# A change to a kernel

A Trainium2 kernel in raw Bass for eight cores. Each change is traced through the code before it is run; then its result is given, and at the end why.

## The inputs

The reference program's inputs, by name, type and shape, before any split over the cores:

~~~text
L0_attn_x: float32 [2, 1024, 128]
L0_attn_qkv_w: float32 [128, 384]
L0_attn_qkv_b: float32 [384]
L0_attn_w1w: float32 [128, 64]
L0_attn_w2w: float32 [128, 64]
L0_attn_r1w: float32 [128, 64]
L0_attn_r2w: float32 [128, 64]
L0_attn_memv_w: float32 [128, 128]
L0_attn_memv_b: float32 [128]
L0_attn_memg_w: float32 [128, 16]
L0_attn_memg_b: float32 [16]
L0_attn_mem_scale: float32 [16]
L0_attn_out_w: float32 [128, 128]
L0_attn_out_b: float32 [128]
L0_ffn_Wg: float32 [128, 8]
L0_ffn_W1: float32 [8, 128, 512]
L0_ffn_b1: float32 [8, 512]
L0_ffn_W2: float32 [8, 512, 128]
L0_ffn_b2: float32 [8, 128]
L1_attn_q_w: float32 [128, 128]
L1_attn_q_b: float32 [128]
L1_attn_k_w: float32 [128, 128]
L1_attn_k_b: float32 [128]
L1_attn_v_w: float32 [128, 128]
L1_attn_v_b: float32 [128]
L1_attn_o_w: float32 [128, 128]
L1_attn_o_b: float32 [128]
L1_ffn_ln1_g: float32 [128]
L1_ffn_ln1_b: float32 [128]
L1_ffn_Wqkv: float32 [128, 384]
L1_ffn_bqkv: float32 [384]
L1_ffn_Wo: float32 [128, 128]
L1_ffn_bo: float32 [128]
L1_ffn_ln2_g: float32 [128]
L1_ffn_ln2_b: float32 [128]
L1_ffn_gate_w: float32 [128, 8]
L1_ffn_W1: float32 [8, 128, 512]
L1_ffn_b1: float32 [8, 512]
L1_ffn_W2: float32 [8, 512, 128]
L1_ffn_b2: float32 [8, 128]
L1_ffn_rW1: float32 [128, 512]
L1_ffn_rb1: float32 [512]
L1_ffn_rW2: float32 [512, 128]
L1_ffn_rb2: float32 [128]
L1_ffn_coef_w: float32 [128, 2]
L1_ffn_coef_b: float32 [2]
~~~

## The kernel

This version passes the check below. Parts that the changes do not touch are left out, as marked.

~~~python
from contextlib import ExitStack
import numpy as np
import concourse.bass as bass
from concourse import mybir
ALU = mybir.AluOpType
ACT = mybir.ActivationFunctionType
AX_X = mybir.AxisListType.X
F32 = mybir.dt.float32
BF16 = mybir.dt.bfloat16
F32R = mybir.dt.float32r
P = 128
BATCH, SEQ, DIM = 2, 1024, 128
TB = SEQ // P
NT = BATCH * TB
HEADS, DH = 16, DIM // 16
WIN = 32
PADDED = SEQ + 2 * WIN
SPAN = P + 2 * WIN
WQ = P - 2 * WIN
EXPERTS, FFN = 8, 512
FC = FFN // P
BLK = 512
CORES = 8
SHARES = CORES // BATCH
QT = TB // SHARES
ALL, OWN, QUARTER = range(NT), range(TB), range(TB, TB + QT)
CAPACITY = 2 * 2 * BATCH * SEQ // EXPERTS
PARTS = 3
ROWS = 6 * DH
MAXROW = 32
LOAD_ROWS = ROWS + PARTS
STACK = 96
QUAD = 32
SCALE = float(DH) ** -0.5
EPS = 1e-5
LINE = 6
PHI = LINE * (LINE + 1) // 2
CHUNKS = 3
CH = HEADS * PHI // CHUNKS
DECAY = 0.99
PAIRS = [(0, 1), (0, 2), (0, 3), (1, 2), (1, 3), (2, 3)]
Q_PART = [0, 0, 1, 0, 2, 1]
K_PART = [0, 1, 0, 2, 0, 1]
WARM = 96
GATHER = QUAD
LOGITS1 = EXPERTS + 2
HEAD_ROWS = [range(g * DH + (PARTS if g * DH >= MAXROW else 0), (g + 1) * DH + (PARTS if g * DH >= MAXROW else 0))
             for g in range(6)]
CONST_COLS = {"ident": P, "quarter": SHARES, "rank": EXPERTS, "pair_sum": CHUNKS * HEADS, "gather": GATHER,
              "gather_window": 2 * GATHER}
MASK_COLS = {"ident": P, "before": P, "ones": P, "own_first": P, "foreign_first": P, "later_key": P, "later_query": P,
             "window_keys": SPAN, "window_queries": WQ}
VEC = {"f0_b1": 0, "f1_b1": 32, "rb1": 64, "a0_b": 68, "f1_b": 71, "ln1_g": 74, "ln1_b": 75, "ln2_g": 76,
       "ln2_b": 77, "a1_qb": 78, "a1_kb": 79}
ROW = {"a0_vb": (0, 128), "f1_vb": (128, 128), "a1_vb": (256, 128), "a0_ob": (384, 128), "f1_ob": (512, 128),
       "a1_ob": (640, 128), "memv_b": (768, 128), "memg_b": (896, 16), "mem_scale": (912, 16), "coef_b": (928, 2)}
def quads(tiles):
    return [tiles[at:at + 4] for at in range(0, len(tiles), 4)]
def offsets(cols):
    out, at = {}, 0
    for name, n in cols.items():
        out[name] = (at, n)
        at += n
    return out, at
RING = 3
BANKED = ("max", "rows", "mem_write", "mem_read", "mem_sums")
class Mode:
    def __init__(self, kind):
        self.kind = kind
# ... lines 70 to 106 left out
        self.R, self.S = len(self.steps), 2 * len(self.steps)
# ... lines 108 to 110 left out
        self.before = [sum(self.halves[:s]) for s in range(self.S + 1)]
        self.H = self.before[-1]
    def width(self, r):
        return SEQ // 2 if self.kind == "causal" and r == self.R - 1 else SEQ
    def buffer(self, k, s):
        return (self.S * k + s) % 4
    def schedule(self, with_b, with_a, carry=True):
        at_step = {}
        for hh in range(2):
# ... lines 120 to 151 left out
        for hh in range(2):
# ... lines 153 to 188 left out
    def with_norms(self, events):
        out, due = [], []
        last = max([m for m, e in enumerate(events) if e[0] == "max"], default=-1)
        for m, e in enumerate(events):
            out.append(e)
            if e[0] == "max":
                out += due
                due = []
            elif e[0] == "gather":
                (due if m < last else out).append(("norm",) + e[1:])
        return out + due
# ... lines 200 to 202 left out
    def __init__(self):
        self.w, self.w2 = [0, 0], [0, 0]
def build(nc, d, out):
    co, nconst = offsets(CONST_COLS)
    mo, nmask = offsets(MASK_COLS)
    CAUSAL, FULL, WINDOW, SHARE = (Mode(kind) for kind in ("causal", "full", "window", "quarter"))
    with ExitStack() as ctx:
        def sb(name, shape, dt=F32):
            return ctx.enter_context(nc.sbuf_tensor(name, shape, dt))
        def ps(name, shape):
            return ctx.enter_context(nc.psum_tensor(name, shape, F32))
        def sem(name):
            return ctx.enter_context(nc.semaphore(name))
        q_dram = nc.dram_tensor("q_stack_dram", (BATCH, HEADS, LOAD_ROWS, SEQ), BF16, kind="Internal").ap()
        k_dram = nc.dram_tensor("k_stack_dram", (BATCH, HEADS, LOAD_ROWS, PADDED), BF16, kind="Internal").ap()
        q_heads = q_dram.rearrange("b h r t -> (b h) r t")
        k_heads = k_dram.rearrange("b h r t -> (b h) r t")
        X = sb("X", [P, NT, DIM])
        LX = sb("LX", [P, NT, DIM])
        XN = sb("XN", [P, NT, DIM])
        XT = sb("XT", [P, BATCH, PADDED])
# ... lines 224 to 234 left out
        row = sb("row", [1, 930])
        b2_0 = sb("b2_0", [WARM, DIM])
        b2_1 = sb("b2_1", [WARM, DIM])
        def C(name):
            return const[:, co[name][0]:co[name][0] + co[name][1]]
        def M(name):
            return masks[:, mo[name][0]:mo[name][0] + mo[name][1]]
        def R(name):
            return row[0:1, ROW[name][0]:ROW[name][0] + ROW[name][1]]
        ident, identb = C("ident"), M("ident")
        a0_qkv = sb("a0_qkv", [P, 3 * DIM])
        a0_out = sb("a0_out", [P, DIM])
# ... lines 247 to 273 left out
        memval_rows = memval[0:WARM].rearrange("e t c -> e (t c)")
        coefT = memval_rows[0:EXPERTS + 1, :]
        Qp = [sb(f"Qp_{k}", [P, BATCH, SEQ], BF16) for k in range(PARTS)]
        Kp = [sb(f"Kp_{k}", [P, BATCH, PADDED], BF16) for k in range(PARTS)]
        rest = sb("rest", [P, BLK])
        QS = [[sb(f"QS_{k}_{hh}", [STACK, SEQ], BF16) for hh in range(2)] for k in range(2)]
        KS = [[sb(f"KS_{k}_{hh}", [STACK, PADDED], BF16) for hh in range(2)] for k in range(2)]
        V = sb("V", [P, BATCH * HEADS, TB, DH])
        attention_only = ExitStack()
        VW_all = attention_only.enter_context(nc.sbuf_tensor("VW", [P, 3 * NT * HEADS * LINE], F32))
        AOT = attention_only.enter_context(nc.sbuf_tensor("AOT", [P, NT * P], F32))
        attention_only.close()
        experts_only = ExitStack()
        XS = [experts_only.enter_context(nc.sbuf_tensor(f"XS_{m}", [P, NT * P // BLK, BLK], F32R)) for m in range(2)]
        W1S = [[experts_only.enter_context(nc.sbuf_tensor(f"W1S_{k}_{m}", [P, FFN], F32R)) for m in range(2)] for k in range(2)]
        experts_only.close()
        ctx.enter_context(nc.sbuf_tensor("attention_or_experts", [P, 3 * NT * HEADS * LINE + NT * P], F32))
        VW = VW_all[:, 0:BATCH * HEADS * 2 * TB * DH].rearrange("p (b u d) -> p b u d", b=BATCH * HEADS, u=2 * TB)
        VJ = [sb(f"VJ_{k}", [P, 2, 2 * TB, QUAD]) for k in range(2)]
        PT = [Qp[k][:, :, :].rearrange("p b t -> p (b t)").bitcast(F32) for k in range(PARTS)] + [sb("PT", [P, SEQ])[:, :]]
        OT = [sb(f"OT_{k}", [P, BLK]) for k in range(2)]
        zeros = sb("zeros", [P, QUAD])
        negmax2 = sb("negmax2", [P, 2, TB, 2])
        negmax = sb("negmax", [P, 2, TB])
        negrest = sb("negrest", [P, 2, TB])
        negparts = sb("negparts", [P, 2, TB, PARTS], BF16)
        rden = sb("rden", [P, 4, 2])
        AO = sb("AO", [P, TB, BATCH * HEADS, DH])
        pts = hidden_all[:, :, :, :].rearrange("p k c b -> p (k c b)")\
            .rearrange("p (t g h c) -> p t g h c", t=NT, g=4, h=HEADS)
        n_line = NT * HEADS * LINE
        Lw, Lr, sq = (VW_all[:, k * n_line:(k + 1) * n_line].rearrange("p (t h c) -> p t h c", t=NT, h=HEADS)
                      for k in range(3))
        prod = [sb(f"prod_{k}", [P, NT, HEADS]) for k in range(2)]
        norm = sb("norm", [P, NT, HEADS])
        rnorm = [sb(f"rnorm_{k}", [P, NT, HEADS]) for k in range(2)]
        hid = hidden_all[:, :, :, :].rearrange("p k c b -> p (k c b)")
        n_group = 4 * HEADS * PHI
        phiW, phiR = ([a.rearrange("p (t f) -> p t f", t=4) for a in bufs] for bufs in (
            (XN[:, :, :].rearrange("p t c -> p (t c)")[:, 0:n_group], LX_all[:, 0:n_group], AOT[:, 0:n_group], hid[:, 0:n_group]),
            (hid[:, n_group:2 * n_group], hid[:, 2 * n_group:3 * n_group])))
        decay = sb("decay", [CH, P])
        state = [W1[k][0:CH, 0:CHUNKS * (P + 1)].rearrange("p (c t) -> p c t", c=CHUNKS) for k in range(2)]
        weighted = [W2[k][0:CH, 0:CHUNKS, :] for k in range(2)]
        score_in = sb("score_in", [P, NT, HEADS])
        gates = sb("gates", [P, NT, HEADS])
        row_wide = sb("row_wide", [P, HEADS + 2])
        scale16, coef_b = row_wide[:, 0:HEADS], row_wide[:, HEADS:HEADS + 2]
        gated = sb("gated", [P, NT])
# ... lines 323 to 332 left out
        s_ready, s_free = sem("s_ready"), sem("s_free")
        dve_step, pool_step = sem("dve_step"), sem("pool_step")
        var_ready, std_ready = sem("var_ready"), sem("std_ready")
        xn_ready, xt_ready = sem("xn_ready"), sem("xt_ready")
# ... lines 337 to 348 left out
        vj_ready = sem("vj_ready")
        a_ready, a_free = sem("a_ready"), sem("a_free")
        negmax_ready = sem("negmax_ready")
        negparts_ready, rows_ready = sem("negparts_ready"), sem("rows_ready")
        rows_out = sem("rows_out")
# ... lines 354 to 367 left out
        LOADS = [
# ... lines 369 to 413 left out
        FIRST = 7
        PLAN = [("moe", ALL), ("attn", CAUSAL), ("moe", OWN), ("l1", FULL), ("attn", WINDOW), ("l1", SHARE)]
        ATTN_OF = {
# ... lines 417 to 422 left out
        def tile_cols(t, shift=0):
            at = WIN + t % TB * P + shift
            return XT[:, t // TB, at:at + P]
        def run_jobs(mode, run):
            run(-1, 1, mode.schedule(False, True))
            run(0, 0, mode.schedule(True, True, False))
            for j in range(1, mode.jobs - 1):
                run(j, j % 2, mode.schedule(True, True))
            run(mode.jobs - 1, 1, mode.schedule(True, False))
            run(mode.jobs, 0, mode.schedule(False, False))
        def heads_of(t, mode):
            b = 0 if mode.kind == "quarter" else t // TB
            return AO[:, t % TB, b * HEADS:(b + 1) * HEADS, :]
        def cols_of(tiles):
            at = WIN + tiles[0] % TB * P
            return XT[:, tiles[0] // TB, at:at + len(tiles) * P]
        def tiles_of(a, tiles):
            return a[:, tiles[0]:tiles[-1] + 1]
        projection_items = []
        def parts_of(which, b, at, width):
            off = (WIN if which else 0) + at
            return [p[:, b, off:off + width] for p in (Kp if which else Qp)]
        def pair_products(engine, lines, dst, g):
            line = lines[:, 4 * g:4 * g + 4, :, :].rearrange("p t h c -> p (t h) c")
            out = dst[:, :, :].rearrange("p t (h c) -> p (t h) c", c=PHI)
            at = 0
            for a in range(LINE):
                n = LINE - a
                ins = engine.tensor_tensor(out[:, :, at:at + n], line[:, :, a:LINE],
                                           line[:, :, a:a + 1].broadcast_to([P, 4 * HEADS, n]), ALU.mult)
                at += n
            return ins
        def line_part(engine, link, dst, i1, i2, c, written, prods):
            a, b = PAIRS[c]
            if written and c in (1, 4):
                a, b = b, a
            link(engine.tensor_tensor(prods[0], pts[:, :, i1, :, a], pts[:, :, i2, :, b], ALU.mult))
            link(engine.tensor_tensor(prods[1], pts[:, :, i1, :, b], pts[:, :, i2, :, a], ALU.mult))
            at = LINE - 1 - c if written else c
            link(engine.tensor_tensor(dst[:, :, :, at], prods[0], prods[1], ALU.subtract))
        def scale_lines(engine, dst, which, half):
            ts = slice(half * TB, (half + 1) * TB)
            lines = dst[:, ts, :, :].rearrange("p t h c -> p (t h) c")
            return engine.tensor_tensor(lines, lines, rnorm[which][:, ts, :].rearrange("p t h -> p (t h)").unsqueeze(2)
                                        .broadcast_to([P, TB * HEADS, LINE]), ALU.mult)
        block = ctx.enter_context(nc.Block())
        @block.sync
        def _(sp):
# ... lines 471 to 474 left out
            for dst, src in LOADS[:FIRST]:
                sp.dma_start(dst, src).then_inc(first_loaded, 16)
            for dst, src in LOADS[FIRST:]:
                sp.dma_start(dst, src).then_inc(loaded, 16)
            def experts(layer, tiles):
                w1, w2 = d[f"L{layer}_ffn_W1"], d[f"L{layer}_ffn_W2"]
                nblk = len(quads(tiles))
                for e in range(EXPERTS + layer):
# ... lines 483 to 490 left out
                    if n.w[k]:
                        sp.wait_ge(y_done, n.u + 2 + nblk * max(e - 1, 0))
                    sp.dma_start(W2[k][:, :, :], second.rearrange("(c p) o -> p c o", p=P)).then_inc(w2_in[k], 16)
                    n.w[k] += 1
                n.u += nblk * (EXPERTS + layer)
            def fix_rows():
                sp.wait_ge(set_up, 3)
                n3 = HEADS * PARTS
                for b in range(BATCH):
                    sp.dma_start(q_dram[b, :, MAXROW:MAXROW + PARTS, :], KS[0][1][0:n3, 0:SEQ]).then_inc(fixed_rows, 16)
                    sp.dma_start(k_dram[b, :, MAXROW:MAXROW + PARTS, :], KS[0][0][0:n3, :]).then_inc(fixed_rows, 16)
                sp.wait_ge(fixed_rows, 64)
                sp.wait_ge(set_up, 4)
            def stacks(mode):
                if not n.parts:
                    fix_rows()
                def load(j, k, hh):
                    for dst, src, w in ((QS, q_heads, mode.QW), (KS, k_heads, PADDED)):
                        sp.dma_start(dst[k][hh][0:LOAD_ROWS, 0:w], src[2 * j + hh, :, 0:w]).then_inc(stack_in[k][hh], 16)
                for b in range(mode.batches):
                    for which, (parts, part_of, dst) in enumerate(((Qp, Q_PART, q_dram), (Kp, K_PART, k_dram))):
# ... lines 512 to 547 left out
        def _(pool):
            n = Count()
            def link(ins):
                n.step += 1
                ins.then_inc(pool_step, 1)
                pool.wait_ge(pool_step, n.step)
# ... lines 554 to 580 left out
            def memory():
                pool.wait_ge(pts_ready, NT // 2)
                for c in range(LINE // 2, LINE):
                    line_part(pool, link, Lw, 3, 0, c, True, [p[:, :, :] for p in prod])
                pool.wait_ge(half_written, 1)
                pool.tensor_tensor(sq[:, :, :, :], Lw[:, :, :, :], Lw[:, :, :, :], ALU.mult).then_inc(sq_ready, 1)
                pool.wait_ge(rnorm_ready, 1)
                for half in range(2):
                    ins = scale_lines(pool, Lw, 0, half)
                link(ins)
            def copy_v(mode, j, k):
                if mode.kind == "window":
                    ins = pool.tensor_copy(VJ[k][:, :, :, 0:DH], VW[:, 2 * j:2 * j + 2, :, :])
                else:
                    ins = pool.tensor_copy(VJ[k][:, :, 0:TB, 0:DH], V[:, 2 * j:2 * j + 2, :, :])
                ins.then_inc(vj_ready, 1)
            def run(mode, j, k, events):
# ... lines 598 to 600 left out
                for what, s, prev in events:
                    jj = j - 1 if prev else j
                    if what == "split":
                        pool.wait_ge(negmax_ready, n.rows + 2 * ja + (s + 1))
                        parts = [negparts[:, s, 0:tq, m] for m in range(PARTS)]
                        link(pool.tensor_copy(parts[0], negmax[:, s, 0:tq]))
                        link(pool.tensor_tensor(negrest[:, s, 0:tq], negmax[:, s, 0:tq], parts[0], ALU.subtract))
                        link(pool.tensor_copy(parts[1], negrest[:, s, 0:tq]))
                        pool.tensor_tensor(parts[2], negrest[:, s, 0:tq], parts[1], ALU.subtract).then_inc(negparts_ready, 1)
                    elif what == "gather" and s == 1 and with_a:
                        pool.wait_ge(gathered, n.o + 2 * jj + 2)
                        copy_v(mode, ja, ka)
            def attention(mode):
                n.vp += len(mode.key_tiles) // (2 if mode.kind == "window" else 4)
                pool.wait_ge(v_in_place, n.vp)
                copy_v(mode, 0, 0)
                copy_v(mode, 1, 1)
                def job(j, k, events):
                    if mode is CAUSAL and 0 <= j < NT // 4:
                        pair_products(pool, Lw, phiW[j], j).then_inc(phiw_ready, 1)
                    run(mode, j, k, events)
                run_jobs(mode, job)
                n.rows += 2 * mode.jobs
                n.o += 2 * mode.jobs
# ... lines 625 to 630 left out
        def _(pe):
            n = Count()
            def v_bank():
                k = n.v
                n.v += 1
                pe.wait_ge(v_free, k + 1)
                return pV[k % 2]
            def s_bank():
                k = n.s
                n.s += 1
                pe.wait_ge(s_free, k + 1)
                return pO[k % 2][:, :]
            def turn4(src):
                bank = s_bank()
                for q, a in enumerate(src):
                    ins = pe.transpose(bank[:, q * P:(q + 1) * P], a, ident)
                ins.then_inc(s_ready, 1)
            def norm_turn(tiles):
                for quad in quads(tiles):
                    n.xn += 1
                    n.xt += 1
                    pe.wait_ge(xn_ready, n.xn)
                    turn4([XN[:, t, :] for t in quad])
            def wait_xt():
                pe.wait_ge(xt_ready, n.xt)
# ... lines 656 to 669 left out
                        pe.matmul(bank[:, 0:len(tiles) * EXPERTS], M("before"),
                                  tiles_of(pick, tiles).rearrange("p t e -> p (t e)"),
                                  start=True, stop=False, skip_group_check=True)
# ... lines 673 to 706 left out
            def up(k, u, blk, w):
                for c in range(FC):
                    pe.wait_ge(gelu_done, FC * u + (c + 1))
                    for m, (wp, xp) in enumerate(((0, 0), (0, 1), (1, 0))):
                        ins = pe.matmul(pU[c][:, 0:w], W1S[k][wp][:, c * P:(c + 1) * P],
                                        XS[xp][:, blk, 0:w], start=(m == 0), stop=(m == 2))
                    ins.then_inc(h_ready, 1)
            def down(k, u, w):
                pe.wait_ge(gelu_done, FC * u + 2 * FC)
                pe.wait_ge(w2_in[k], 16 * n.w2[k])
                pe.wait_ge(y_free, u + 1)
                y = pO[u % 2]
                for r in range(w // P):
                    for c in range(FC):
                        ins = pe.matmul(y[:, r * P:(r + 1) * P], hidden[u % 2][:, c, r * P:(r + 1) * P], W2[k][:, c, :],
                                        start=(c == 0), stop=(c == FC - 1))
                ins.then_inc(y_done, 1)
            def first_up(tiles):
                pe.wait_ge(x_split, n.xs + 1)
                n.w[0] += 1
                pe.wait_ge(w1_split[0], n.w[0])
                up(0, n.u, 0, len(quads(tiles)[0]) * P)
            def experts(layer, tiles):
# ... lines 730 to 733 left out
                for m, (e, b) in enumerate(units):
                    if m or not begun:
                        if e == 0:
                            pe.wait_ge(x_split, n.xs + b + 1)
# ... lines 738 to 750 left out
            def project(mode):
# ... lines 752 to 755 left out
                for which, b, at, width, _ in mode.projections:
                    bank = v_bank()
                    pe.matmul(bank[:, 0:width], w[:, which * DIM:(which + 1) * DIM], XT[:, b, WIN + at:WIN + at + width],
                              start=True, stop=True).then_inc(v_ready, 1)
                if mode.kind == "causal":
                    memory_lines()
                wv = w[:, 2 * DIM:3 * DIM]
                if mode.kind == "window":
                    for q in range(2 * len(mode.key_tiles) // 4):
                        bank = s_bank()
# ... lines 766 to 773 left out
                else:
                    for quad in quads(mode.key_tiles):
                        bank = s_bank()
                        for r, t in enumerate(quad):
                            o = bank[:, r * P:(r + 1) * P]
                            pe.matmul(o, tile_cols(t), wv, start=True, stop=False)
                            ins = pe.matmul(o, valid[0:1, WIN:WIN + P], R(a["vb"]), start=False, stop=True)
                        ins.then_inc(s_ready, 1)
                        n.vp += 1
            emptied = [None] * RING
            def slot_bank():
                k = n.slot % RING
                n.slot += 1
                if emptied[k]:
                    pe.wait_ge(*emptied[k])
                return k, pA[k]
            def max_part(mode, k, a, o):
                hh, u = divmod(a, mode.U)
                t, at, w = mode.units[u]
                Q, K = QS[k][hh], KS[k][hh]
                if mode.kind == "window":
                    for m in range(2):
                        pe.matmul(o[:, m * SPAN:(m + 1) * SPAN], Q[:, (t + m) * P:(t + m + 1) * P],
                                  K[:, (t + m) * P:(t + m) * P + SPAN], start=(m == 0), stop=False, skip_group_check=True)
                    return pe.matmul(o[:, 0:2 * SPAN].rearrange("p (m s) -> p m s", m=2), identb,
                                     M("window_keys").unsqueeze(1).broadcast_to([P, 2, SPAN]),
                                     start=False, stop=True, skip_group_check=True)
                last = mode.kind == "causal" and at + w == (t + 1) * P
                ins = pe.matmul(o[:, 0:w], Q[:, t * P:(t + 1) * P], K[:, WIN + at:WIN + at + w],
                                start=True, stop=not last, skip_group_check=True)
                if last:
                    ins = pe.matmul(o[:, w - P:w], identb, M("later_key"), start=False, stop=True, skip_group_check=True)
                return ins
            def score_part(mode, k, s, half, o):
                hh, r = divmod(s, mode.R)
                Q, K = QS[k][hh], KS[k][hh]
                if mode.kind == "window":
                    per_bank = BLK // WQ
                    for m in range(per_bank):
                        at = (half * per_bank + m) * WQ
                        pe.matmul(o[:, m * WQ:(m + 1) * WQ], K[:, at:at + P], Q[:, at:at + WQ],
                                  start=(m == 0), stop=False, skip_group_check=True)
                    return pe.matmul(o.rearrange("p (u t) -> p u t", u=per_bank), identb,
                                     M("window_queries").unsqueeze(1).broadcast_to([P, per_bank, WQ]),
                                     start=False, stop=True, skip_group_check=True)
                causal = mode.kind == "causal"
                diagonals = []
                for kt, col in mode.steps[r]:
                    at, query = col, kt * P if causal else 0
                    end = mode.QW
                    while query < end:
                        w = min(BLK - at % BLK, end - query)
                        if at // BLK == half:
                            x = at % BLK
                            ins = pe.matmul(o[:, x:x + w], K[:, WIN + kt * P:WIN + (kt + 1) * P], Q[:, query:query + w],
                                            start=(x == 0), stop=not causal, skip_group_check=True)
                        at, query = at + w, query + w
                    if causal and col // BLK == half:
                        diagonals.append(col % BLK)
                for x in diagonals:
                    ins = pe.matmul(o[:, x:x + P], identb, M("later_query"), start=False, stop=True, skip_group_check=True)
                return ins
            def value_part(mode, k, p):
                hh, m = divmod(p, mode.V)
                g, halves = mode.products[m]
                v, out = VJ[k], pO[hh]
                if mode.kind == "window":
                    e = PT[mode.buffer(k, hh)]
                    for b in range(TB // 2):
                        for c in range(2):
                            for h in range(2):
                                u, at = 2 * (2 * b + h) + c, QUAD * (2 * c + h)
                                ins = pe.matmul(out[at:at + QUAD, b * WQ:(b + 1) * WQ], v[:, hh, u, :],
                                                e[:, u * WQ:(u + 1) * WQ], start=(b == 0), stop=(b == TB // 2 - 1),
                                                skip_group_check=True)
                    return ins
                causal = mode.kind == "causal"
                products = {}
                tq = mode.TQ
                for r in mode.groups[g]:
                    e = PT[mode.buffer(k, mode.R * hh + r)].rearrange("p (q t) -> p q t", t=P)
                    for kt, col in mode.steps[r]:
                        q0 = kt if causal else 0
                        for h in range(2):
                            quad = 2 * (kt % 2) + h
                            mine = [q for q in range(q0, tq) if q % 2 == h and q // (TB // 2) in halves]
                            if not mine:
                                continue
                            start = kt < 2 and 0 in halves
                            if mine[0] > 1:
                                if start:
# ... lines 865 to 868 left out
                            products.setdefault(quad, []).append(
                                (v[:, hh, kt, :], e[:, at:at + 2 * len(mine) - 1:2, :], mine[0] // 2 * P, len(mine) * P, start))
                for m in range(max(len(a) for a in products.values())):
                    for quad, a in sorted(products.items()):
                        if m < len(a):
                            w, e, at, width, start = a[m]
                            o = out[QUAD * quad:QUAD * (quad + 1), at:at + width]
                            if len(e.shape) == 3:
                                o = o.rearrange("p (q t) -> p q t", t=P)
                            ins = pe.matmul(o, w, e, start=start, stop=(p % mode.V == mode.V - 1), skip_group_check=True)
                return ins
            def gather_part(mode, s):
                for b in range(mode.TQ // 2):
                    cols = slice(b * GATHER, (b + 1) * GATHER)
                    if mode.kind == "window":
                        for c in range(2):
                            ins = pe.matmul(pO[s][c * WQ:(c + 1) * WQ, cols], OT[s][:, b * WQ:(b + 1) * WQ],
                                            C("gather_window")[:, c * GATHER:(c + 1) * GATHER], start=True, stop=True)
                    else:
                        ins = pe.matmul(pO[s][:, cols], OT[s][:, b * P:(b + 1) * P], C("gather"), start=True, stop=True)
                return ins
# ... lines 890 to 946 left out
            def attention(mode):
                pe.wait_ge(v_free, n.v + 2)
                pe.wait_ge(s_free, n.s + 2)
                pe.wait_ge(v_in_place, n.vp)
                run_jobs(mode, lambda j, k, events: run(mode, j, k, events))
                n.a += 2 * mode.U * mode.jobs
                n.g += mode.H * mode.jobs
                n.o += 2 * mode.jobs
                n.rows += 2 * mode.jobs
                n.jobs += mode.jobs
                pe.wait_ge(o_free, n.o + 2)
# ... lines 958 to 972 left out
            def memory_lines():
                for q in range(NT // 2):
                    bank = s_bank()
                    for r in range(2):
                        t = 2 * q + r
                        pe.matmul(bank[:, r * 256 + P:(r + 1) * 256], tile_cols(t, -1),
                                  lines_w[:, 2:4, :].rearrange("p a b -> p (a b)"), start=True, stop=True)
                        ins = pe.matmul(bank[:, r * 256:r * 256 + 192], tile_cols(t),
                                        lines_w[:, 0:3, :].rearrange("p a b -> p (a b)"), start=True, stop=True)
                    ins.then_inc(s_ready, 1)
# ... lines 983 to 997 left out
            def turn_weights():
                pe.wait_ge(loaded, 16 * len(LOADS[FIRST:]))
                bank = s_bank()
                pe.transpose(bank[:, 0:P], vec_rows[:, :], ident).then_inc(s_ready, 1)
                turn4([a1_raw[:, q, :] for q in range(4)])
                bank = v_bank()
                at = ROW["mem_scale"][0]
                pe.matmul(bank[:, 0:HEADS + 2], valid[0:1, WIN:WIN + P], row[0:1, at:at + HEADS + 2], start=True, stop=True)\
                  .then_inc(v_ready, 1)
                pe.wait_ge(vec_done, 2)
# ... lines 1008 to 1038 left out
            def s_take():
                k = n.s
                n.s += 1
                act.wait_ge(s_ready, k + 1)
                return pO[k % 2][:, :]
            def deviation(tiles):
                n.var += 1
                act.wait_ge(var_ready, n.var)
                act.activation(tiles_of(std, tiles), tiles_of(mv, tiles)[:, :, 1], ACT.Sqrt).then_inc(std_ready, 1)
            def norm_turn(tiles, gb=None):
                deviation(tiles)
                for quad in quads(tiles):
                    bank = s_take()[:, 0:len(quad) * P]
                    dst = cols_of(quad)
                    if gb is None:
                        ins = act.activation(dst, bank, ACT.Copy)
                    else:
                        ins = act.activation(dst, bank, ACT.Identity, scale=vec[:, gb:gb + 1], bias=vec[:, gb + 1:gb + 2])
                    ins.then_inc(s_free, 1)
                    act.wait_ge(s_free, n.s + 2)
                    act.sem_inc(xt_ready, 1)
# ... lines 1060 to 1079 left out
            def gelus(u, w, k):
                act.wait_ge(y_done, u + 1)
                for c in range(FC):
                    act.wait_ge(h_ready, FC * u + (c + 1))
                    act.activation(hidden[u % 2][:, c, 0:w], pU[c][:, 0:w], ACT.Gelu,
                                   bias=bias1[k][:, c:c + 1]).then_inc(gelu_done, 1)
            def experts(layer, tiles):
                begun = n.u > 0
                if not begun:
                    act.preload_act_table(ACT.Gelu)
                for e in range(EXPERTS + layer):
                    if e or not begun:
                        n.bias1 += 1
                        act.wait_ge(bias1_ready, n.bias1)
                    for b, block in enumerate(quads(tiles)):
                        if e or b or not begun:
                            gelus(n.u, len(block) * P, e % 2)
                        n.u += 1
# ... lines 1098 to 1156 left out
            def attention(mode):
                act.wait_ge(stack_stored, n.stored)
                run_jobs(mode, lambda j, k, events: run(mode, j, k, events))
                n.g += mode.H * mode.jobs
                n.p += 2 * mode.V * mode.jobs
                n.rows += 2 * mode.jobs
            def out_proj(mode):
                for quad in quads(mode.out_tiles):
                    bank = s_take()
                    act.activation(AOT[:, quad[0] * P:(quad[-1] + 1) * P], bank[:, 0:len(quad) * P], ACT.Copy)\
                       .then_inc(s_free, 1)
                    act.wait_ge(s_free, n.s + 2)
                    act.sem_inc(aot_ready, 1)
            def memory_lines():
                for q in range(NT // 2):
                    bank = s_take()
                    act.activation(pts[:, 2 * q:2 * q + 2, :, :, :].rearrange("p t g h c -> p (t g h c)"), bank[:, :], ACT.Copy)\
                       .then_inc(s_free, 1)
                    act.wait_ge(s_free, n.s + 2)
                    act.sem_inc(pts_ready, 1)
            def memory():
                for q in range(4):
                    bank = s_take()
                    act.activation(memval[:, 4 * q:4 * q + 4, :].rearrange("p t c -> p (t c)"), bank[:, :], ACT.Copy)\
                       .then_inc(s_free, 1)
                act.wait_ge(sig_in, 1)
                act.activation(gates[:, :, :], gates[:, :, :], ACT.Sigmoid).then_inc(sig_out, 1)
                for which in range(2):
                    act.wait_ge(norm_in, which + 1)
                    act.activation(norm[:, :, :], norm[:, :, :], ACT.Sqrt).then_inc(norm_out, 1)
            def memory_gate():
                act.wait_ge(sig_in, 2)
                act.activation(score_in[:, :, :], score_in[:, :, :], ACT.Sigmoid).then_inc(sig_out, 1)
            def turn_weights():
                bank = s_take()
                act.activation(vec[:, :], bank[:, 0:P], ACT.Copy).then_inc(s_free, 1)
                bank = s_take()
                act.activation(a1_w[:, :, :].rearrange("p a b -> p (a b)"), bank[:, :], ACT.Copy).then_inc(s_free, 1)
                act.wait_ge(s_free, n.s + 2)
                act.sem_inc(vec_done, 2)
# ... lines 1197 to 1222 left out
        def _(dve):
            n = Count()
            def link(ins):
                n.step += 1
                ins.then_inc(dve_step, 1)
                dve.wait_ge(dve_step, n.step)
            def v_take():
                k = n.v
                n.v += 1
                dve.wait_ge(v_ready, k + 1)
                return pV[k % 2]
            def layer_norm(src, dst, tiles, signal=True):
                for t in tiles:
                    if t % 4 == 0 and n.u == 0:
# ... lines 1237 to 1242 left out
                var = tiles_of(mv, tiles)[:, :, 1]
                dve.tensor_scalar(var, var, EPS, None, ALU.add).then_inc(var_ready, 1)
                n.std += 1
                dve.wait_ge(std_ready, n.std)
# ... lines 1247 to 1255 left out
            def bc(ap, k):
                return ap.unsqueeze(2).broadcast_to([P, ap.shape[1], k])
            def pick_largest(src, dst, m, tiles):
                found, rank = tiles_of(g[2], tiles), tiles_of(s1[:, 11], tiles)
                link(dve.tensor_reduce(m, src, AX_X, ALU.max))
                link(dve.tensor_tensor(found, src, bc(m, EXPERTS), ALU.is_equal))
                link(dve.tensor_tensor(found, found, C("rank").unsqueeze(1).broadcast_to([P, len(tiles), EXPERTS]), ALU.mult))
                link(dve.tensor_reduce(rank, found, AX_X, ALU.max))
                link(dve.tensor_tensor(dst, found, bc(rank, EXPERTS), ALU.is_equal))
            def gate(layer, seen, tiles):
# ... lines 1266 to 1299 left out
                else:
# ... lines 1301 to 1315 left out
                    for which, (pick, w) in enumerate(((pick1, w1), (pick2, w2))):
# ... lines 1317 to 1322 left out
                        link(dve.tensor_tensor(kept, kept, bc(w[:, 0:len(tiles)], EXPERTS), ALU.mult))
                    dve.tensor_tensor(coefs, tiles_of(g[2], tiles), tiles_of(g[3], tiles), ALU.add).then_inc(coef_ready, 1)
                split_tokens(tiles, 1 if n.u else 0, len(quads(tiles)))
                for quad in quads(tiles):
                    bank = v_take()
                    x4 = tiles_of(X, quad).rearrange("p t c -> p (t c)")
                    dve.tensor_tensor(x4, bank[:, 0:len(quad) * P], x4, ALU.add).then_inc(v_free, 1)
                dve.wait_ge(v_free, n.v + 2)
            def add_unit(u, block, e):
                dve.wait_ge(y_done, u + 3)
                dve.wait_ge(y_free, u + 2)
                for r, t in enumerate(block):
                    ins = dve.scalar_tensor_tensor(X[:, t, :], pO[u % 2][:, r * P:(r + 1) * P], coef[:, e, t:t + 1],
                                                   X[:, t, :], ALU.mult, ALU.add)
                ins.then_inc(y_free, 1)
            def take_bias(k, at):
                dve.tensor_scalar(bias1[k][:, :], vec[:, at:at + FC], 1.0, None, ALU.mult).then_inc(bias1_ready, 1)
            def split_tokens(tiles, first, stop):
                if first == 0:
                    n.xt += len(quads(tiles))
                    dve.wait_ge(xt_ready, n.xt)
                for b in range(first, stop):
                    block = quads(tiles)[b]
                    x, w = cols_of(block), len(block) * P
                    link(dve.tensor_copy(XS[0][:, b, 0:w], x))
                    dve.tensor_tensor(XS[1][:, b, 0:w], x, XS[0][:, b, 0:w].bitcast(F32), ALU.subtract).then_inc(x_split, 1)
            def split_w1(k):
                uses = n.w[k]
                n.w[k] += 1
                dve.wait_ge(w1_in[k], 16 * uses + 16)
                dve.tensor_copy(W1S[k][0][:, :], W1[k][:, :]).then_inc(w1_high[k], 1)
                dve.wait_ge(w1_high[k], uses + 1)
                dve.tensor_tensor(W1S[k][1][:, :], W1[k][:, :], W1S[k][0][:, :].bitcast(F32), ALU.subtract).then_inc(w1_split[k], 1)
            def prepare(layer, e):
                take_bias(e % 2, VEC["f1_b1" if layer else "f0_b1"] + FC * e)
                split_w1(e % 2)
            def experts(layer, tiles):
                blocks, last = quads(tiles), EXPERTS + layer - 1
                single = len(blocks) == 1
                if n.u == 0:
                    prepare(layer, 0)
                if single:
                    prepare(layer, 1)
                for e in range(last + 1):
                    for b, block in enumerate(blocks):
                        if single and e + 2 <= last:
                            dve.wait_ge(gelu_done, FC * (n.u + 2))
                            prepare(layer, e + 2)
                        elif not single and b == len(blocks) // 4 and e < last:
                            prepare(layer, e + 1)
                        add_unit(n.u, block, e)
                        n.u += 1
                dve.wait_ge(y_free, n.u + 2)
            def project(mode):
                for which, b, at, width, last in mode.projections:
                    bank = v_take()[:, 0:width]
                    cols = parts_of(which, b, at, width)
# ... lines 1380 to 1383 left out
                    dve.wait_ge(first_part, n.first)
                    dve.scalar_tensor_tensor(left, bank, vec[:, bias:bias + 1], cols[0], ALU.add, ALU.subtract)\
                       .then_inc(v_free, 1)
                    dve.wait_ge(v_free, n.v + 2)
                    link(dve.tensor_copy(cols[1], left))
                    link(dve.tensor_tensor(cols[2], left, cols[1], ALU.subtract))
                    if last:
                        dve.sem_inc(parts_ready, 1)
            def run(mode, j, k, events, base):
                U = mode.U
                ja, ka = j + 1, 1 - k
                c = 0
                for what, s, prev in events:
                    jj = j - 1 if prev else j
                    bank = pA[n.slot % RING]
                    n.slot += what in BANKED
                    if what == "max":
                        dve.wait_ge(a_ready, n.a + 2 * U * ja + (s + 1))
                        hh, u = divmod(s, U)
                        t, at, w = mode.units[u]
                        if mode.kind == "window":
                            src = bank[:, 0:2 * SPAN].rearrange("p (m s) -> p m s", m=2)
                            dst = negmax2[:, hh, t:t + 2, 0]
                        else:
                            src, dst = bank[:, 0:w], negmax2[:, hh, t, at // BLK:at // BLK + 1]
                        dve.tensor_reduce(dst, src, AX_X, ALU.max, negate=True).then_inc(a_free, 1)
                    elif what == "split":
                        dve.wait_ge(a_free, n.a + 2 + 2 * U * ja + U * (s + 1))
                        tq = mode.TQ
                        dve.tensor_tensor(negmax[:, s, 0:tq], negmax2[:, s, 0:tq, 0], negmax2[:, s, 0:tq, 1], ALU.min)\
                           .then_inc(negmax_ready, 1)
                    elif what == "mem_write":
                        start = state[j % 2][:, :, 0:1]
                        if j % TB == 0:
                            dve.memset(start, 0.0).then_inc(dve_step, 1)
                        else:
                            dve.tensor_copy(start, state[1 - j % 2][:, :, P:P + 1]).then_inc(dve_step, 1)
                        c += 1
                        dve.wait_ge(mem_ready, 3 * j + 1)
                        for q in range(CHUNKS):
                            ins = dve.tensor_tensor_scan(
                                state[j % 2][:, q, 1:P + 1], decay[:, :], bank[0:CH, q * P:(q + 1) * P],
                                state[1 - j % 2][:, q, P:P + 1] if j % TB else 0.0, ALU.mult, ALU.add)
                        ins.then_inc(mem_taken, 1)
                    elif what == "mem_read":
                        dve.wait_ge(mem_ready, 3 * j + 2)
                        dve.wait_ge(dve_step, base + c)
                        dve.wait_ge(mem_taken, 3 * j + 1)
                        dve.tensor_tensor(weighted[j % 2][:, :, :], bank[0:CH, 0:CHUNKS * P]
                                          .rearrange("p (c t) -> p c t", c=CHUNKS), state[j % 2][:, :, 0:P], ALU.mult)\
                           .then_inc(mem_taken, 1)
                    elif what == "mem_sums":
                        t = j - 1
                        dve.wait_ge(mem_ready, 3 * t + 3)
                        dve.tensor_tensor(score_in[:, t, :], bank[:, 0:HEADS], scale16, ALU.mult).then_inc(mem_taken, 1)
                    elif what == "norm":
                        dve.wait_ge(o_free, n.o + 2 * jj + (s + 2))
                        dve.wait_ge(gathered, n.o + 2 * jj + (s + 1))
                        nb, head = mode.TQ // 2, 2 * jj + s
                        o = pO[s][:, 0:nb * GATHER].rearrange("p (b f) -> p b f", b=nb)[:, :, 0:2 * (DH + 1)]\
                            .rearrange("p b (h d) -> p b h d", h=2)
                        c += 1
                        dve.reciprocal(rden[:, 0:nb, :], o[:, :, :, DH]).then_inc(dve_step, 1)
                        dve.wait_ge(dve_step, base + c)
                        dve.tensor_tensor(AO[:, 0:mode.TQ, head, :].rearrange("p (b h) d -> p b h d", h=2), o[:, :, :, 0:DH],
                                          rden[:, 0:nb, :].unsqueeze(3).broadcast_to([P, nb, 2, DH]), ALU.mult)\
                            .then_inc(o_free, 1)
                return c
            def attention(mode):
                if mode.kind in ("causal", "window"):
                    link(dve.memset(negmax2[:, :, :, 1], 3e38))
                def job(j, k, events):
                    if mode is CAUSAL and j in (1, 4, 8):
                        g = (1, 4, 8).index(j) + 1
                        pair_products(dve, Lr, phiR[g % 2], g).then_inc(phir_ready, 1)
                    n.step += run(mode, j, k, events, n.step)
                run_jobs(mode, job)
                n.a += 2 * mode.U * mode.jobs
                n.o += 2 * mode.jobs
                dve.wait_ge(o_free, n.o + 2)
            def out_proj(mode):
                for quad in quads(mode.out_tiles):
                    bank = v_take()[:, 0:len(quad) * P]
                    x4, lx4, x1 = (tiles_of(a, quad).rearrange("p t c -> p (t c)") for a in (X, LX, XN))
                    if mode.kind in ("full", "quarter"):
                        dve.tensor_tensor(x1, bank, lx4, ALU.add).then_inc(v_free, 1)
                        dve.wait_ge(v_free, n.v + 2)
                        link(dve.scalar_tensor_tensor(x4, x1, 0.5, x4, ALU.mult, ALU.add))
                    else:
                        dve.tensor_tensor(x4, bank, x4, ALU.add).then_inc(v_free, 1)
                dve.wait_ge(v_free, n.v + 2)
            def memory():
                dve.wait_ge(pts_ready, NT // 2)
                prods = [rest[:, m * NT * HEADS:(m + 1) * NT * HEADS].rearrange("p (t h) -> p t h", h=HEADS)
# ... lines 1478 to 1489 left out
                for m, (squares, which) in enumerate(((sq_read, 1), (sq, 0))):
                    if which == 0:
                        dve.wait_ge(sq_ready, 1)
                    link(dve.tensor_reduce(norm[:, :, :].rearrange("p t h -> p (t h)"),
                                           squares[:, :, :, :].rearrange("p t h c -> p (t h) c"), AX_X, ALU.add))
                    dve.tensor_scalar(norm[:, :, :], norm[:, :, :], 1e-24, None, ALU.max).then_inc(norm_in, 1)
                    dve.wait_ge(norm_out, m + 1)
                    recip = dve.reciprocal(rnorm[which][:, :, :], norm[:, :, :])
# ... lines 1498 to 1506 left out
            def memory_gate():
                dve.wait_ge(mem_taken, 3 * NT)
                dve.sem_inc(sig_in, 1)
                dve.wait_ge(sig_out, 2)
                link(dve.tensor_tensor(score_in[:, :, :], score_in[:, :, :], gates[:, :, :], ALU.mult))
                link(dve.tensor_reduce(gated[:, :], score_in[:, :, :], AX_X, ALU.add))
                link(dve.tensor_scalar(gated[:, :], gated[:, :], 1.0 / HEADS, None, ALU.mult))
            def add_memory():
                for t in range(NT):
                    a = heads_of(t, CAUSAL)
                    ins = dve.scalar_tensor_tensor(a, memval[:, t, :].rearrange("p (h d) -> p h d", h=HEADS),
                                                   gated[:, t:t + 1], a, ALU.mult, ALU.add)
                link(ins)
                dve.sem_inc(ao_ready, 1)
            def select_quarter():
                mine = tiles_of(X, QUARTER)
                for q in range(SHARES):
                    theirs = X[:, q * QT:(q + 1) * QT, :]
                    pick = C("quarter")[:, q:q + 1]
                    if q == 0:
                        link(dve.tensor_scalar(mine, theirs, pick, None, ALU.mult))
                    else:
                        link(dve.scalar_tensor_tensor(mine, theirs, pick, mine, ALU.mult, ALU.add))
            dve.sem_inc(v_free, 2)
            dve.sem_inc(y_free, 2)
# ... lines 1532 to 1570 left out
_INS = ['L0_attn_x', 'L0_attn_qkv_w', 'L0_attn_qkv_b', 'L0_attn_w1w', 'L0_attn_w2w', 'L0_attn_r1w', 'L0_attn_r2w',
# ... lines 1572 to 1578 left out
    at = np.arange(P)
# ... lines 1580 to 1584 left out
    def put(where, cols, name, value):
        where[:, cols[name][0]:cols[name][0] + cols[name][1]] = value
# ... lines 1587 to 1613 left out
def kernel(**inputs):
# ... lines 1615 to 1620 left out
    for core in range(CORES):
# ... lines 1622 to 1624 left out
    d = {name[3:-5]: nc.dram_tensor(name, a.shape, mybir.dt.from_np(a.dtype), kind="ExternalInput").ap()
         for name, a in per_core[0].items()}
    out = nc.dram_tensor("out_0_dram", (SEQ // SHARES, DIM), F32, kind="ExternalOutput").ap()
# ... lines 1628 to 1632 left out
~~~

## The check

Each version is built for the chip and then run in the instruction-level simulator with its race detector on. The run must end, and the outputs must be finite and agree with the reference within bounds. A version can fail by a data race, a semaphore race, a deadlock, NaN or inf, wrong values, a read of memory that it has not written, or a refusal by the build. The simulator fills memory that was never written with NaN and refuses most reads of bytes that still belong to an earlier tile.

## Change 1, to the kernel above

~~~diff
--- before.py
+++ after.py
@@ -295,6 +295,7 @@
         zeros = sb("zeros", [P, QUAD])
         negmax2 = sb("negmax2", [P, 2, TB, 2])
         negmax = sb("negmax", [P, 2, TB])
+        diagmax = sb("diagmax", [P, 2, TB])
         negrest = sb("negrest", [P, 2, TB])
         negparts = sb("negparts", [P, 2, TB, PARTS], BF16)
         rden = sb("rden", [P, 4, 2])
@@ -798,12 +799,8 @@
                     return pe.matmul(o[:, 0:2 * SPAN].rearrange("p (m s) -> p m s", m=2), identb,
                                      M("window_keys").unsqueeze(1).broadcast_to([P, 2, SPAN]),
                                      start=False, stop=True, skip_group_check=True)
-                last = mode.kind == "causal" and at + w == (t + 1) * P
-                ins = pe.matmul(o[:, 0:w], Q[:, t * P:(t + 1) * P], K[:, WIN + at:WIN + at + w],
-                                start=True, stop=not last, skip_group_check=True)
-                if last:
-                    ins = pe.matmul(o[:, w - P:w], identb, M("later_key"), start=False, stop=True, skip_group_check=True)
-                return ins
+                return pe.matmul(o[:, 0:w], Q[:, t * P:(t + 1) * P], K[:, WIN + at:WIN + at + w],
+                                 start=True, stop=True, skip_group_check=True)
             def score_part(mode, k, s, half, o):
                 hh, r = divmod(s, mode.R)
                 Q, K = QS[k][hh], KS[k][hh]
@@ -1406,12 +1403,24 @@
                             dst = negmax2[:, hh, t:t + 2, 0]
                         else:
                             src, dst = bank[:, 0:w], negmax2[:, hh, t, at // BLK:at // BLK + 1]
-                        dve.tensor_reduce(dst, src, AX_X, ALU.max, negate=True).then_inc(a_free, 1)
+                        if mode.kind == "causal" and at + w == (t + 1) * P:
+                            if w > P:
+                                dve.tensor_reduce(dst, src[:, 0:w - P], AX_X, ALU.max, negate=True)
+                            dve.tensor_tensor_reduce(src[:, w - P:w], src[:, w - P:w], M("later_key"), 1.0, -3e38, ALU.add, ALU.max,
+                                                     diagmax[:, hh, t:t + 1]).then_inc(a_free, 1)
+                        else:
+                            dve.tensor_reduce(dst, src, AX_X, ALU.max, negate=True).then_inc(a_free, 1)
                     elif what == "split":
                         dve.wait_ge(a_free, n.a + 2 + 2 * U * ja + U * (s + 1))
                         tq = mode.TQ
-                        dve.tensor_tensor(negmax[:, s, 0:tq], negmax2[:, s, 0:tq, 0], negmax2[:, s, 0:tq, 1], ALU.min)\
-                           .then_inc(negmax_ready, 1)
+                        least = dve.tensor_tensor(negmax[:, s, 0:tq], negmax2[:, s, 0:tq, 0], negmax2[:, s, 0:tq, 1], ALU.min)
+                        if mode.kind == "causal":
+                            least.then_inc(dve_step, 1)
+                            c += 1
+                            dve.wait_ge(dve_step, base + c)
+                            least = dve.scalar_tensor_tensor(negmax[:, s, 0:tq], diagmax[:, s, 0:tq], -1.0, negmax[:, s, 0:tq],
+                                                             ALU.mult, ALU.min)
+                        least.then_inc(negmax_ready, 1)
                     elif what == "mem_write":
                         start = state[j % 2][:, :, 0:1]
                         if j % TB == 0:
@@ -1450,7 +1459,9 @@
                             .then_inc(o_free, 1)
                 return c
             def attention(mode):
-                if mode.kind in ("causal", "window"):
+                if mode.kind == "causal":
+                    link(dve.memset(negmax2[:, :, :, :], 3e38))
+                elif mode.kind == "window":
                     link(dve.memset(negmax2[:, :, :, 1], 3e38))
                 def job(j, k, events):
                     if mode is CAUSAL and j in (1, 4, 8):
~~~

### Trace

1. Hunks in diff order.
   - Hunk 1: allocates `diagmax`, `[P, 2, TB]` fp32, 2*8*4 = 64 bytes per partition.
   - Hunk 2: in `max_part`, the non-window path becomes one matmul with `start=True, stop=True`. The causal mask matmul into `o[:, w - P:w]` goes. Banks `pA[0..2]`.
   - Hunk 3, "max" in the DVE `run`: the causal diagonal unit now reduces `src[:, 0:w - P]` into `negmax2` when `w > P`. A `tensor_tensor_reduce` then adds `later_key` in place in PSUM, with its maximum going to `diagmax[:, hh, t:t + 1]`, and increments `a_free`.
   - Hunk 3, "split": in causal mode the first `min` increments `dve_step` and is waited for. A `scalar_tensor_tensor` then folds in `-diagmax` and increments `negmax_ready`.
   - Hunk 4: the causal memset covers all of `negmax2`; window mode keeps column 1.

2. Space. Growth is 64 bytes and the declarations are partly left out (constants), so no total can be formed. `diagmax` is declared after `attention_only` and `experts_only` are closed and `attention_or_experts` is entered, so it does not alter the overlay. It shares bytes with no other live tensor.

3. Mask meaning. The old line computed `identb` transposed times `M("later_key")`, which is `later_key` itself, added to `o[:, w - P:w]` with queries on partitions and keys on the free axis. The new line adds `M("later_key")` to `src[:, w - P:w]`, and `src` is `bank[:, 0:w]`. Rows, columns and width 128 agree (`MASK_COLS["later_key"]` is P). The addend is the same.

4. PE side. The single matmul starts and stops its own group, so `start=True` clears the bits of the bank and overwrites w columns. The returned instruction is still the last matmul of the unit, so whatever increment the left-out `run` attaches to it moves with it. No wait belonged to the removed matmul. `identb` remains used by `score_part` and the window path.

5. Operands of `tensor_tensor_reduce`. in0 is PSUM fp32, in1 is SBUF, and out is PSUM fp32. The Trainium skill allows at most one tensor input from PSUM and asks for a 4-byte dtype on a PSUM write; both hold. in1 may be 2 bytes wide, since the engine converts on read. Out and in0 are the same access pattern, and a PSUM operand rules out the two-port mode that breaks partial overlaps. The argument order (out, in0, in1, scale, initial, op0, op1, accumulator) is plausible, but no printed use of this builder confirms it. That leaves a small risk of refusal.

6. Which units write what, in causal mode (unit list in the left-out `__init__`, blocks read from `at // BLK`):
   - t = 0: at 0, w 128. Only `diagmax[.., 0]` is written, and `negmax2[.., 0, 0]` and `[.., 0, 1]` must come from elsewhere.
   - t = 3: at 0, w 512. The reduce takes columns 0:384 into column 0, and the diagonal takes 384:512.
   - t = 4: the unit at 0 has 512 != 640 and takes the plain reduce into column 0. The unit at 512, w 128, has 640 = 5*128, so it is diagonal only and column 1 is untouched.
   - t = 7: plain reduce at 0. The unit at 512, w 512, reduces 384 columns into column 1 and 128 go to the diagonal.
   Could an untouched slot be unwritten or stale? `link(dve.memset(negmax2[:, :, :, :], 3e38))` precedes `run_jobs`. No causal unit ever writes `[.., 0, 0]` or column 1 for t ≤ 4, so 3e38 persists over all jobs. It is neutral under `min`.

7. Arithmetic at split. For t = 7 the first `min` gives -max over keys 0:896, and the second gives min(-diagmax, that), which is -max over all allowed keys. For t = 0, min(3e38, 3e38) followed by -diagmax gives -diagmax. Starting at -3e38 with `max` leaves a finite score, since the diagonal itself is unmasked. `scalar_tensor_tensor(out, in0, scalar, in1, op0, op1)` matches the order used in `add_unit`. The values agree with the old ones.

8. Does "split" see finished writes? Each max event still increments `a_free` exactly once, in either branch, so `n.a + 2 + 2 * U * ja + U * (s + 1)` keeps its meaning. The last unit's increment comes from the instruction that writes `diagmax`. The plain reduce before it has no increment. Is it covered? The Trainium skill calls the VectorE queue strict FIFO with a pipeline flush between operations, while warning that the flush alone does not make a dependent read safe and a semaphore does. Here a semaphore wait on the later instruction stands between, so the read of `negmax2` comes after both. The two unlinked neighbours touch disjoint data: columns 0:w-P against w-P:w, and `negmax2` against `diagmax`.

9. Bank reuse. The PE waits on `emptied[k]` before refilling a slot, and that threshold is set in the left-out `run`. The increment now sits on the last DVE access of the bank, the in-place write included, so a wait for it orders both the read and the write before the next matmul. An increment on the earlier reduce would have let the PE in too soon; it has none.

10. The `dve_step` count. `n.step += run(mode, j, k, events, n.step)` passes the current count as base and adds the returned c. In a causal job, each "split" adds 1 through `then_inc(dve_step, 1)` and `c += 1`, then waits for base + c. On the first call, j = -1, the linked memset has already advanced `n.step`, so the first split waits for base + 1, which its own instruction supplies.
    In a middle job, `mem_write` makes c = m. A split before `mem_read` makes it m + 1, and `mem_read` waits for base + m + 1, already issued. "norm" works alike. `pair_products` uses `phir_ready` and does not touch the count. Only DVE instructions increment `dve_step` in the printed code, so no foreign increment can meet the wait, and none waits for a later instruction.

11. `negmax` for the Pool. The partial value is written first, but `negmax_ready` is raised only by `least` after the branch: the second instruction in causal mode, the first elsewhere. Its count stays one per split, so `n.rows + 2 * ja + (s + 1)` holds. The read of the partial `negmax` by the second instruction is separated by the wait on base + c.
    Could the first write meet the Pool's reads of the previous job? It sits where the old write sat, behind the same `a_free` threshold. That threshold depends on later maxima, whose place in the schedule is left out, and nothing moved earlier.

12. `diagmax` reuse. The next job's `tensor_tensor_reduce` for the same hh follows the split's read on the same in-order queue, and no other engine touches `diagmax`. First reads are safe: all eight t of each hh get a diagonal unit before split s, and `tq` is at most TB.

13. Mode changes. FULL writes both halves of every t through the unchanged branch. WINDOW writes column 0 for all t and memsets column 1. The 3e38 left in column 0 is overwritten there.

14. Weighing. No race, count mismatch or unwritten slot follows from the printed lines. The riskiest new access is the in-place PSUM write by the DVE in a ring bank, closed by `.then_inc(a_free, 1)` on that same instruction. What remains is builder acceptance of `tensor_tensor_reduce` and its argument meaning. The forecast is a pass.

Verdict before the run: it passes the check (chance of passing: 80 in 100).

### Result

The version passed the check. It also gave the right result on a Trainium2 chip.

## Why change 1 passed

A near version failed with a data race:

~~~text
RaceCondition: Single-core race (core 0)
WRITE(seen_keys) without proper synchronization with prior op WRITE(seen_keys) which is DVE instruction #364, but this WRITE is only synchronized with DVE instructions through #362.
Prior Instruction I-15804 : DVE TENSOR_TENSOR_REDUCE_ADD_MAX out=[dt.float32@seen_keys_set:[[128, 128], [1, 128]], dt.float32@diagmax_set+3:[[16, 128], [1, 1]]] in=[dt.float32@banks_set+384:[[3072, 128], [1, 128]], dt.bfloat16@masks_set+640:[[1152, 128], [1, 128]], -300000000000000000000000000000000000000, 1] isa_opcode=174 verify=True op_name=TENSOR_TENSOR_REDUCE_ADD_MAX rd1_en=True subdim=0 shape=CustomDveShape.TTSS imm2=0.0 row=1 perf_max=0 stateful=False 
[cut]
~~~

From that version to this one:

~~~diff
--- before.py
+++ after.py
@@ -297,5 +297,4 @@
         negmax = sb("negmax", [P, 2, TB])
         diagmax = sb("diagmax", [P, 2, TB])
-        seen_keys = sb("seen_keys", [P, P])
         negrest = sb("negrest", [P, 2, TB])
         negparts = sb("negparts", [P, 2, TB, PARTS], BF16)
@@ -1408,5 +1407,5 @@
                             if w > P:
                                 dve.tensor_reduce(dst, src[:, 0:w - P], AX_X, ALU.max, negate=True)
-                            dve.tensor_tensor_reduce(seen_keys[:, :], src[:, w - P:w], M("later_key"), 1.0, -3e38, ALU.add, ALU.max,
+                            dve.tensor_tensor_reduce(src[:, w - P:w], src[:, w - P:w], M("later_key"), 1.0, -3e38, ALU.add, ALU.max,
                                                      diagmax[:, hh, t:t + 1]).then_inc(a_free, 1)
                         else:
~~~

The riskiest change is that each causal diagonal unit writes an elementwise result that nobody reads. This version writes it in place, to `src[:, w - P:w]` in the ring bank `pA[n.slot % RING]`, and `.then_inc(a_free, 1)` sits on that instruction. In the printed code the PE refills a slot only after `pe.wait_ge(*emptied[k])`, and the DVE then waits for `a_ready`. A later DVE write to that bank is therefore ordered through the PE. The threshold in `emptied` is left out.

The near version sent every result to one buffer, `seen_keys`. The message names WRITE(seen_keys) against WRITE(seen_keys) of #364, with the later write synchronized only through #362. The prior instruction has `diagmax_set+3` and `banks_set+384`, so it is the t = 3 unit. The later write is likely the t = 4 diagonal. Counting back from #364, #363 is the t = 3 reduce and #362 is the linked memset of `negmax2`, which the DVE waited for through `dve_step` (instruction mapping inferred, not run).

The deciding rule: for the detector, two DVE writes to the same bytes need a semaphore path or an explicit drain between them, and queue order does not count. The Trainium skill calls the queue strict FIFO, yet says the drain does not make a dependent read safe. It reports no harm from two ordered writes of unread scratch.

The values hold because `negmax2` is preset to 3e38, and the split waits on `dve_step` between its two instructions.

The trace in hindsight. The forecast was right. Step 9 decided it, through `a_free` on the in-place write, but it rested on the left-out setting of `emptied` and looked only at the next matmul, not at the next DVE write. Step 12 closes `diagmax` reuse with "the same in-order queue". That is true of the queue, but the near message shows it is not enough for the detector. The pass shows that the detector finds the reuse ordered, by a path the printed lines do not fully show. The pass also settles step 5's doubt: the build accepts `tensor_tensor_reduce` with this argument order. The recounted values agree: 64 bytes for `diagmax`, columns 0:384 for t = 3, keys 0:896 for t = 7, and base + 1 for the first split.

To carry over. When a fused reduction must also write an elementwise result nobody reads, check what orders successive writes of that result. One shared scratch buffer needs a semaphore path or an explicit drain between its successive writes under this detector, while a ring bank already handed back and forth between engines can supply such a path.
